# A change to a kernel

A Trainium2 kernel in Tile for eight cores. Each change is traced through the code before it is run; then its result is given, and at the end why.

## The reference

~~~python
import numpy as np
import jax
import jax.numpy as jnp
def _softmax(x, axis=-1):
    return jax.nn.softmax(x, axis=axis)
def _gelu(x):
    return jax.nn.gelu(x, approximate=True)
def _silu(x):
    return jax.nn.silu(x)
def _sigmoid(x):
    return jax.nn.sigmoid(x)
def _layernorm(x, axis=-1, eps=1e-05):
    m = jnp.mean(x, axis=axis, keepdims=True)
    v = jnp.var(x, axis=axis, keepdims=True)
    return (x - m) / jnp.sqrt(v + eps)
def _scatter_add(tgt, idx, src, axis=0):
    return tgt.at[idx].add(src)
def _segment_sum(src, seg, n):
    return jax.ops.segment_sum(src, seg, n)
kernel_name = 'mk_seq_postln_d1_jaxref_r8_f4a712'
def setup_float32(seed: int=0):
    np.random.seed(seed)
    _w = jnp.asarray
    def _L0_attn_setup():
        import jax, jax.numpy as jnp
        import numpy as np
        B, T, DM = (2, 256, 128)
        DH = 128
        NH = DM // DH
        ROTARY_BASE = 10000.0
        def fractional_rope(x, base):
            dh = x.shape[-1]
            rot, skip = jnp.split(x, 2, axis=-1)
            width = rot.shape[-1]
            half = width // 2
            t = rot.shape[-2]
            positions = jnp.arange(t)[:, None]
            dims = jnp.arange(half)
            ang_freqs = jnp.power(base, -dims / half)[None, :]
            radians = positions * ang_freqs
            cos = jnp.cos(radians).astype(x.dtype)
            sin = jnp.sin(radians).astype(x.dtype)
            even, odd = jnp.split(rot, 2, axis=-1)
            r_even = even * cos - odd * sin
            r_odd = even * sin + odd * cos
            return jnp.concatenate([r_even, r_odd, skip], axis=-1)
        key = jax.random.key(0)
        ks = jax.random.split(key, 5)
        scale = (1.0 / DM) ** 0.5
        x = jax.random.normal(ks[0], (B, T, DM), dtype=jnp.float32)
        wq = jax.random.normal(ks[1], (NH, DM, DH), dtype=jnp.float32) * scale
        wk = jax.random.normal(ks[2], (NH, DM, DH), dtype=jnp.float32) * scale
        wv = jax.random.normal(ks[3], (NH, DM, DH), dtype=jnp.float32) * scale
        wo = jax.random.normal(ks[4], (NH * DH, DM), dtype=jnp.float32) * (1.0 / (NH * DH)) ** 0.5
        return {'x': x, 'wq': wq, 'wk': wk, 'wv': wv, 'wo': wo}
    _L0_attn_in = _L0_attn_setup()
    def _L0_ffn_setup():
        import jax, jax.numpy as jnp
        import numpy as np
        def _binarize(w):
            alpha = jax.lax.stop_gradient(jnp.mean(jnp.abs(w), axis=1, keepdims=True))
            bw = alpha * jnp.sign(w)
            return w + jax.lax.stop_gradient(bw - w)
        key = jax.random.key(0)
        k1, k2, k3, k4, k5 = jax.random.split(key, 5)
        D, H = (128, 512)
        x = jax.random.normal(k1, (64, 196, D), dtype=jnp.float32)
        w1 = jax.random.normal(k2, (H, D), dtype=jnp.float32) * 0.02
        b1 = jax.random.normal(k3, (H,), dtype=jnp.float32) * 0.02
        w2 = jax.random.normal(k4, (D, H), dtype=jnp.float32) * 0.02
        b2 = jax.random.normal(k5, (D,), dtype=jnp.float32) * 0.02
        return {'x': x, 'w1': w1, 'b1': b1, 'w2': w2, 'b2': b2}
    _L0_ffn_in = _L0_ffn_setup()
    _d = {'L0_attn_x': _L0_attn_in['x'], 'L0_attn_wq': _L0_attn_in['wq'], 'L0_attn_wk': _L0_attn_in['wk'], 'L0_attn_wv': _L0_attn_in['wv'], 'L0_attn_wo': _L0_attn_in['wo'], 'L0_ffn_w1': _L0_ffn_in['w1'], 'L0_ffn_b1': _L0_ffn_in['b1'], 'L0_ffn_w2': _L0_ffn_in['w2'], 'L0_ffn_b2': _L0_ffn_in['b2']}
    _x0 = _d['L0_attn_x']
    _d['L0_attn_x'] = jax.random.normal(jax.random.fold_in(jax.random.key(0), 1), (8, 1024, 128), dtype=_x0.dtype)
    del _x0
    return _d
def reference_float32(L0_attn_x, L0_attn_wq, L0_attn_wk, L0_attn_wv, L0_attn_wo, L0_ffn_w1, L0_ffn_b1, L0_ffn_w2, L0_ffn_b2):
    def _L0_attn_ref(x, wq, wk, wv, wo):
        import jax, jax.numpy as jnp
        import numpy as np
        B, T, DM = (2, 256, 128)
        DH = 128
        NH = DM // DH
        ROTARY_BASE = 10000.0
        def fractional_rope(x, base):
            dh = x.shape[-1]
            rot, skip = jnp.split(x, 2, axis=-1)
            width = rot.shape[-1]
            half = width // 2
            t = rot.shape[-2]
            positions = jnp.arange(t)[:, None]
            dims = jnp.arange(half)
            ang_freqs = jnp.power(base, -dims / half)[None, :]
            radians = positions * ang_freqs
            cos = jnp.cos(radians).astype(x.dtype)
            sin = jnp.sin(radians).astype(x.dtype)
            even, odd = jnp.split(rot, 2, axis=-1)
            r_even = even * cos - odd * sin
            r_odd = even * sin + odd * cos
            return jnp.concatenate([r_even, r_odd, skip], axis=-1)
        b, t, dm = x.shape
        q = jnp.einsum('btd,hdk->bhtk', x, wq)
        k = jnp.einsum('btd,hdk->bhtk', x, wk)
        v = jnp.einsum('btd,hdk->bhtk', x, wv)
        q = fractional_rope(q, ROTARY_BASE)
        k = fractional_rope(k, ROTARY_BASE)
        inv_sqrt_dh = DH ** (-0.5)
        q = q * inv_sqrt_dh
        k = k * inv_sqrt_dh
        s = jnp.einsum('bhik,bhjk->bhij', q, k)
        i = jnp.arange(t)[:, None]
        j = jnp.arange(t)[None, :]
        mask = jnp.less(i, j).astype(s.dtype)
        s = s - 1e+30 * mask
        p = jax.nn.softmax(s, axis=-1)
        o = jnp.einsum('bhij,bhjv->bihv', p, v)
        o = jnp.reshape(o, (b, t, NH * DH))
        return jnp.einsum('bto,od->btd', o, wo)
    def _L0_ffn_ref(x, w1, b1, w2, b2):
        import jax, jax.numpy as jnp
        import numpy as np
        def _binarize(w):
            alpha = jax.lax.stop_gradient(jnp.mean(jnp.abs(w), axis=1, keepdims=True))
            bw = alpha * jnp.sign(w)
            return w + jax.lax.stop_gradient(bw - w)
        bw1 = _binarize(w1)
        h = jnp.einsum('bsd,hd->bsh', x, bw1) + b1
        h = jax.nn.gelu(h, approximate=False)
        bw2 = _binarize(w2)
        out = jnp.einsum('bsh,dh->bsd', h, bw2) + b2
        return out
    x = L0_attn_x
    x = _layernorm(x + _L0_attn_ref(x, L0_attn_wq, L0_attn_wk, L0_attn_wv, L0_attn_wo), axis=-1)
    x = _layernorm(x + _L0_ffn_ref(x, L0_ffn_w1, L0_ffn_b1, L0_ffn_w2, L0_ffn_b2), axis=-1)
    return x
_drawn_inputs = setup_float32
def setup_float32(seed=0):
    import zlib
    import numpy as np
    out = dict(_drawn_inputs(seed))
    spreads = {}
    factors = {'L0_attn_wq': 6.157, 'L0_attn_wk': 6.087, 'L0_ffn_b1': 8.0, 'L0_ffn_b2': 2.786}
    for name, (base, spread) in spreads.items():
        noise = np.random.default_rng([zlib.crc32(name.encode()), seed]).standard_normal(out[name].shape)
        drawn = base * np.exp(spread * noise) if base else spread * noise
        out[name] = jnp.asarray(drawn.astype(out[name].dtype))
    for name, factor in factors.items():
        out[name] = (out[name] * factor).astype(out[name].dtype)
    return out
def setup_inputs():
    return {k: jnp.asarray(v).astype(jnp.bfloat16) for k, v in setup_float32(0).items()}
def reference(**inputs):
    out = reference_float32(**{k: v.astype(jnp.float32) for k, v in inputs.items()})
    return jax.tree.map(lambda v: v.astype(jnp.bfloat16), out)
~~~

## The kernel

This version passes the check below.

~~~python
import numpy as np
import concourse.bass as bass
import concourse.tile as tile
from concourse import mybir
from concourse.libnrt import (
    CoreAddress,
    get_dma_mask_from_physical,
    logical_to_physical_core_id,
)
F32 = mybir.dt.float32
BF = mybir.dt.bfloat16
ACTF = mybir.ActivationFunctionType
ALU = mybir.AluOpType
AX = mybir.AxisListType
T, D, H = 1024, 128, 512
NB = T // 128
CH = [(0, 256), (256, 256), (512, 256), (768, 256)]
SC = 1.0 / 128.0
RMAX = 1e25
def input_shard_spec():
    return {"L0_attn_x": (("core_a", "core_b", "hbm"), None, None)}
def _tables():
    import ml_dtypes
    bf = ml_dtypes.bfloat16
    freqs = np.power(10000.0, -np.arange(32) / 32.0)
    rad = np.arange(T)[None, :] * freqs[:, None]
    c, s = np.cos(rad), np.sin(rad)
    cos = np.concatenate([c, c, c, c], axis=0)
    sin = np.concatenate([-s, s, -s, s], axis=0)
    rope = np.stack([cos, sin], axis=1).astype(bf)
    return rope
def kernel(tc, ins, outs):
    nc = tc.nc
    E = mybir.EngineType
    rope_np = _tables()
    rope_d = nc.inline_tensor(rope_np, name="ropetab")
    with (
        tc.sbuf_pool(name="cst", bufs=1) as cst,
        tc.sbuf_pool(name="wrk", bufs=4) as wrk,
        tc.psum_pool(name="ps", bufs=1) as ps,
    ):
        recv = [cst.tile([128, 8, tn // 128, D], BF, name=f"recv{i}") for i, (_, tn) in enumerate(CH)]
        with tc.manual_schedule(engines={E.PE, E.DVE, E.Activation, E.Pool, E.SP}):
            k = _Kernel(tc, nc, ins, outs[0], cst, wrk, ps, recv, rope_d)
            k.load()
            with tc.collective(replica_groups=[list(range(8))], shared_outs=[r[:] for r in recv], sems=len(CH) + 1) as cc:
                k.cc = cc
                k.run()
class _Kernel:
    def __init__(self, tc, nc, ins, out, cst, wrk, ps, recv, rope_d):
        self.tc, self.nc, self.ins, self.out = tc, nc, ins, out
        self.cst, self.wrk, self.ps, self.recv = cst, wrk, ps, recv
        self.rope_d = rope_d
        self.z, self.mv, self.rs = {}, {}, {}
        self.pab, self.P = {}, {}
        self.bufs = {}
        self.ob = []
    def sb(self, name, shape, dt=BF):
        t = self.cst.tile(shape, dt, name=name)
        setattr(self, name, t)
        return t
    def obank(self, name):
        t = self.ps.tile([128, 512], F32, tag="o", bufs=2, name=name)
        self.ob.append(t)
        return t
    def buf(self, name, shape, dt):
        if name not in self.bufs:
            self.bufs[name] = self.cst.tile(shape, dt, name=name)
        return self.bufs[name]
    def mid(self, name, dt=F32):
        return self.ps.tile([128, 512], dt, tag="mid", bufs=6, name=name)
    def load(self):
        nc, ins, sb = self.nc, self.ins, self.sb
        ones = sb("ones", [128, 128])
        nc.vector.memset(ones[:], 1.0)
        warm = sb("warm", [128, 512])
        nc.vector.memset(warm[:], 0.0)
        nhalf = sb("nhalf", [128, 8], F32)
        nc.vector.memset(nhalf[:], -0.5)
        x, xf = sb("x", [128, NB, D]), sb("xf", [128, 2, 4, D])
        xr = ins["L0_attn_x"].rearrange("o (n p) d -> p (o n) d", p=128)
        xfr = ins["L0_attn_x"].rearrange("o (c p n) d -> p (o c) n d", c=2, p=128)
        wqk = sb("wqk", [128, 4, 64])
        rope = sb("rope", [128, 2, T])
        wv, wo = sb("wv", [128, 128]), sb("wo", [128, 128])
        w1, w2 = sb("w1", [128, 4, 128]), sb("w2", [128, 512])
        b1, b2 = sb("b1", [128, 4]), sb("b2", [128, 1])
        nc.sync.dma_start(out=xf[:, 0], in_=xfr[:, 0])
        nc.scalar.dma_start(out=wqk[:, 0:4:3, :], in_=ins["L0_attn_wq"][0].rearrange("m (a e) -> m a e", a=2))
        nc.sync.dma_start(out=wqk[:, 1:3, :], in_=ins["L0_attn_wk"][0].rearrange("m (a e) -> m a e", a=2))
        nc.scalar.dma_start(out=rope[:, 0, 0:512], in_=self.rope_d[:, 0, 0:512])
        nc.sync.dma_start(out=rope[:, 1, 0:512], in_=self.rope_d[:, 1, 0:512])
        nc.sync.dma_start(out=xf[:, 1], in_=xfr[:, 1])
        nc.sync.dma_start(out=wv[:], in_=ins["L0_attn_wv"][0])
        nc.sync.dma_start(out=wo[:], in_=ins["L0_attn_wo"][:, :])
        nc.sync.dma_start(out=rope[:, :, 512:1024], in_=self.rope_d[:, :, 512:1024])
        nc.sync.dma_start(out=b1[:], in_=ins["L0_ffn_b1"].rearrange("(p c) -> p c", c=4))
        nc.sync.dma_start(out=b2[:], in_=ins["L0_ffn_b2"].rearrange("(d o) -> d o", o=1))
        nc.sync.dma_start(out=x[:], in_=xr)
        for n, sh in (("xT", [128, T]), ("QT", [128, T]), ("KT", [128, T]), ("V", [128, NB, 132]), ("x1T", [128, T]),
                      ("wsw", [128, 2, 64]), ("wvT", [128, 128]), ("wvo", [128, 128]), ("cen", [128, 128]), ("cen2", [128, 128]),
                      ("s1", [128, 4, 128]), ("s2", [128, 512]), ("w1T", [128, 4, 128]), ("w2T", [128, 4, 128]),
                      ("ident", [128, 128]), ("mask", [128, 128]), ("maskT", [128, 128]), ("zero", [128, 128]), ("resT", [128, 128]),
                      ("res", [128, 128]), ("s1d", [128, 4, 128]), ("junk", [128, 512])):
            sb(n, sh)
        self.C = self.cen[:]
        sb("a1", [128, 4], F32)
        sb("a2", [128, 1], F32)
        sb("rl", [128, 8], F32)
        sb("rlc", [128, 8], F32)
        sb("ok", [128, 8])
        sb("flag", [1, 1], mybir.dt.int32)
        sb("PT", [128, NB, T])
        self.G = [sb(f"G{i}", [128, 4, tn]) for i, (_, tn) in enumerate(CH)]
        self.y = [sb(f"y{i}", [128, tn // 128, D]) for i, (_, tn) in enumerate(CH)]
        g = nc.gpsimd
        g.affine_select(out=self.ident[:], in_=ones[:], pattern=[[-1, 128]], compare_op=ALU.is_equal, fill=0.0, base=0, channel_multiplier=1)
        g.dma_start(out=w1[:], in_=ins["L0_ffn_w1"].rearrange("(p c) d -> p c d", c=4))
        g.dma_start(out=w2[:], in_=ins["L0_ffn_w2"][:, :])
        g.memset(self.zero[:], 0.0)
        g.affine_select(out=self.mask[:], in_=self.zero[:], pattern=[[-1, 128]], compare_op=ALU.is_ge, fill=-1e30, base=0, channel_multiplier=1)
        g.affine_select(out=self.maskT[:], in_=self.zero[:], pattern=[[1, 128]], compare_op=ALU.is_ge, fill=-1e30, base=0, channel_multiplier=-1)
        g.tensor_scalar(out=self.C, in0=self.ident[:], scalar1=-1.0 / 128, scalar2=None, op0=ALU.add)
        g.memset(self.V[:, :, 128:129], 1.0)
        for pr in range(4):
            g.memset(self.buf(f"x1{pr}", [128, 2, 128], BF)[:, :, 127:128], 1.0)
        g.tensor_copy(self.wsw[:, :, 0:32], wqk[:, 0:2, 32:64])
        g.tensor_copy(self.wsw[:, :, 32:64], wqk[:, 0:2, 0:32])
        g.affine_select(out=self.resT[:], in_=self.ident[:], pattern=[[0, 128]], compare_op=ALU.is_gt, fill=-1.0, base=127, channel_multiplier=-1)
    def copy(self, eng, dst, src):
        {"a": self.nc.scalar.copy, "v": self.nc.vector.tensor_copy, "g": self.nc.gpsimd.tensor_copy}[eng](dst, src)
    def xtrans(self, c):
        self.P["xT", c] = [self.mid(f"xT_p{c}{h}", BF) for h in range(2)]
        for k in range(4):
            p = self.P["xT", c][k // 2]
            self.nc.tensor.transpose(p[:, k % 2 * 128:(k % 2 + 1) * 128], self.xf[:, c, k, :], self.ident[:])
    def xtcopy(self, c, h):
        dst = self.xT[:, c * 512:(c + 1) * 512].rearrange("d (p n) -> d n p", n=4)
        self.copy("va"[h], dst[:, h * 2:h * 2 + 2, :], self.P["xT", c][h][:, 0:256].rearrange("d (n p) -> d n p", n=2))
    def projmm(self, c):
        nc = self.nc
        xs = self.xT[:, c * 512:(c + 1) * 512]
        a, b, pc = self.mid(f"pa{c}"), self.mid(f"pb{c}"), self.mid(f"pc{c}")
        mms = [(a, self.wqk[:, 0:2, :]), (b, self.wsw[:, :, :]), (pc, self.wqk[:, 2:4, :])]
        for p, w in mms if c == 0 else (mms[2], mms[0]):
            nc.tensor.matmul(p[:], lhsT=w, rhs=xs, start=True, stop=True)
        t = self.wrk.tile([128, 2, 512], BF, name="t12", bufs=2)
        self.pab[c] = (a, b, pc, t)
    def projswap(self, c):
        self.nc.tensor.matmul(self.pab[c][1][:], lhsT=self.wsw[:, :, :], rhs=self.xT[:, c * 512:(c + 1) * 512], start=True, stop=True)
    def ropemul(self, c, u):
        cs = slice(c * 512, (c + 1) * 512)
        self.nc.vector.tensor_tensor(out=self.pab[c][3][:, u, :], in0=self.pab[c][u][:, 0:512], in1=self.rope[:, u, cs], op=ALU.mult)
    def ropeadd(self, c, eng, dst, p0):
        t = self.pab[c][3]
        eng.tensor_tensor(out=dst[0:64, c * 512:(c + 1) * 512], in0=t[p0:p0 + 64, 0, :], in1=t[p0:p0 + 64, 1, :], op=ALU.add)
    def skip(self, c, u, eng="a"):
        cs = slice(c * 512, (c + 1) * 512)
        dst = (self.KT, self.QT)[u]
        (self.nc.scalar.copy if eng == "a" else self.nc.vector.tensor_copy)(dst[64:128, cs], self.pab[c][2][u * 64:u * 64 + 64, :])
    def wv_trans(self):
        p = self.mid("wT_p", BF)
        self.nc.tensor.transpose(p[:, 0:128], self.wv[:], self.ident[:])
        self.nc.scalar.copy(self.wvT[:], p[:, 0:128])
    def wvo_mm(self):
        p = self.mid("wvo_p")
        self.nc.tensor.matmul(p[:, 0:128], lhsT=self.wvT[:], rhs=self.wo[:], start=True, stop=True)
        self.nc.scalar.copy(self.wvo[:], p[:, 0:128])
    def vproj(self, c):
        pv = self.mid(f"pv{c}")
        for k in range(4):
            b = c * 4 + k
            self.nc.tensor.matmul(pv[:, k * 128:(k + 1) * 128], lhsT=self.xT[:, b * 128:(b + 1) * 128], rhs=self.wvo[:], start=True, stop=True)
        self.P["v", c] = pv
    def vcopy(self, c, eng):
        self.copy(eng, self.V[:, c * 4:(c + 1) * 4, 0:128], self.P["v", c][:].rearrange("p (k d) -> p k d", k=4))
    def w_load_prep(self):
        nc, g = self.nc, self.nc.gpsimd
        nc.scalar.activation(self.s1[:], self.w1[:], ACTF.Sign)
        nc.scalar.activation(self.s2[:], self.w2[:], ACTF.Sign)
        nc.scalar.activation(self.junk[:], self.w2[:], ACTF.Abs, accum_out=self.a2[:])
        nc.vector.tensor_reduce(out=self.a1[:], in_=self.w1[:], axis=AX.X, op=ALU.add, apply_absolute_value=True)
        g.tensor_tensor(out=self.s1d[:], in0=self.s1[:], in1=self.s1[:, :, 127:128].to_broadcast([128, 4, 128]), op=ALU.subtract)
        g.tensor_scalar(out=self.a1[:], in0=self.a1[:], scalar1=1.0 / 128, scalar2=None, op0=ALU.mult)
        g.tensor_tensor(out=self.s1[:], in0=self.s1d[:], in1=self.a1[:].unsqueeze(2).to_broadcast([128, 4, 128]), op=ALU.mult)
        g.tensor_scalar(out=self.a2[:], in0=self.a2[:], scalar1=1.0 / 512, scalar2=None, op0=ALU.mult)
        g.tensor_scalar(out=self.cen2[:], in0=self.cen[:], scalar1=self.a2[:, 0:1], scalar2=None, op0=ALU.mult)
        g.tensor_copy(self.s1[:, :, 127:128], self.b1[:].unsqueeze(2))
        g.tensor_copy(self.resT[:, 127:128], self.b2[:])
    def w1_trans(self):
        p = self.P["w1"] = self.mid("w1T_p", BF)
        for k in range(4):
            self.nc.tensor.transpose(p[:, k * 128:(k + 1) * 128], self.s1[:, k, :], self.ident[:])
    def w2_trans(self):
        p = self.P["w2"] = self.mid("w2T_p")
        s2v = self.s2[:].rearrange("d (p c) -> d c p", c=4)
        for k in range(4):
            self.nc.tensor.matmul(p[:, k * 128:(k + 1) * 128], lhsT=s2v[:, k, :], rhs=self.cen2[:], start=True, stop=True)
    def res_mm(self):
        p = self.P["res"] = self.mid("res_p")
        self.nc.tensor.matmul(p[:, 0:128], lhsT=self.resT[:], rhs=self.C, start=True, stop=True)
    def probs(self, c, j):
        nc = self.nc
        q0 = max(c * 512, j * 128)
        n = (c + 1) * 512 - q0
        st = self.mid(f"st{c}_{j}")
        diag = j >= c * 4
        nc.tensor.matmul(st[:, 0:n], lhsT=self.KT[:, j * 128:(j + 1) * 128], rhs=self.QT[:, q0:q0 + n], start=True, stop=not diag)
        if diag:
            nc.tensor.matmul(st[:, 0:128], lhsT=self.ident[:], rhs=self.maskT[:], start=False, stop=True)
        self.P["st", c, j] = (st, q0, n)
    def exps(self, c, j):
        st, q0, n = self.P["st", c, j]
        self.nc.scalar.activation(self.PT[:, j, q0:q0 + n], st[:, 0:n], ACTF.Exp, scale=SC)
    def values(self, pr, exact=False, us=(0, 1)):
        nc = self.nc
        if 0 in us:
            O = (self.f[1] if exact else self.obank(f"O{pr}"))[:, 0:264].rearrange("p (u d) -> p u d", u=2)
            self.P["O", pr] = O
        O = self.P["O", pr]
        for u in us:
            b = pr * 2 + u
            for j in range(b + 1):
                nc.tensor.matmul(O[:, u, 0:129], lhsT=self.PT[:, j, b * 128:(b + 1) * 128], rhs=self.V[:, j, 0:129], start=(j == 0), stop=(j == b))
    def resid(self, pr):
        self.recip(pr)
        self.merge(pr)
    def recip(self, pr):
        O = self.P["O", pr]
        self.nc.vector.reciprocal(self.rl[:, pr * 2:pr * 2 + 2], O[:, :, 128:129].rearrange("p u o -> p (u o)"))
    def merge(self, pr, us=(0, 1)):
        nc = self.nc
        O = self.P["O", pr]
        z = self.z[pr] = self.buf(f"z{pr}", [128, 2, 128], BF)
        for u in us:
            b = pr * 2 + u
            nc.vector.scalar_tensor_tensor(out=z[:, u, :], in0=O[:, u, 0:128], scalar=self.rl[:, b:b + 1], in1=self.x[:, b, :], op0=ALU.mult, op1=ALU.add)
    def stat1(self, pr):
        self.bn1(pr)
        self.aggr(self.mv[pr], self.P["st6", pr])
        self.power(self.mv[pr], self.rs[pr])
    def pair(self, name):
        return self.buf(f"mv{name}", [128, 2, 2], F32), self.buf(f"rs{name}", [128, 2], F32)
    def bn1(self, pr):
        st6 = self.P["st6", pr] = self.buf(f"st6{pr}", [128, 2, 6], F32)
        self.mv[pr], self.rs[pr] = self.pair(f"a{pr}")
        for u in range(2):
            self.nc.vector.bn_stats(st6[:, u, :], self.z[pr][:, u, :])
    def aggr(self, mv, st6):
        for u in range(2):
            self.nc.vector.bn_aggr(mv[:, u, :], st6[:, u, :])
    def power(self, mv, rs):
        self.nc.gpsimd.tensor_scalar(out=rs[:], in0=mv[:, :, 1], scalar1=1e-5, scalar2=None, op0=ALU.add)
        self.nc.gpsimd.tensor_tensor(out=rs[:], in0=rs[:], in1=self.nhalf[:, 0:2], op=ALU.pow)
    def eps_v(self, mv, rs):
        self.nc.vector.tensor_scalar(out=rs[:], in0=mv[:, :, 1], scalar1=1e-5, scalar2=None, op0=ALU.add)
    def power_p(self, rs):
        self.nc.gpsimd.tensor_tensor(out=rs[:], in0=rs[:], in1=self.nhalf[:, 0:2], op=ALU.pow)
    def norm1(self, pr, eng=None, us=(0, 1)):
        eng = eng or self.nc.vector
        x1 = self.P["x1", pr] = self.buf(f"x1{pr}", [128, 2, 128], BF)
        for u in us:
            eng.tensor_scalar(out=x1[:, u, 0:127], in0=self.z[pr][:, u, 0:127], scalar1=self.mv[pr][:, u, 0:1], scalar2=self.rs[pr][:, u:u + 1], op0=ALU.subtract, op1=ALU.mult)
    def xpose1(self, pr):
        for u in range(2):
            self.nc.tensor.transpose(self.px[:, u * 128:(u + 1) * 128], self.P["x1", pr][:, u, :], self.ident[:])
    def x1copy(self, pr, eng):
        self.copy(eng, self.x1T[:, pr * 256:(pr + 1) * 256], self.px[:, 0:256])
    def guard_clamp(self):
        self.nc.vector.tensor_scalar(out=self.rlc[:], in0=self.rl[:], scalar1=1.0 / RMAX, scalar2=RMAX, op0=ALU.max, op1=ALU.min)
    def guard_ok(self):
        self.nc.vector.tensor_tensor(out=self.ok[:], in0=self.rlc[:], in1=self.rl[:], op=ALU.is_equal)
    def guard_count(self):
        p = self.P["cnt"] = self.f[1][:, 384:385]
        for b in range(NB):
            self.nc.tensor.matmul(p[:, 0:1], lhsT=self.ones[:], rhs=self.ok[:, b:b + 1], start=(b == 0), stop=(b == NB - 1))
    def guard_flag(self):
        self.nc.vector.tensor_scalar(out=self.flag[:], in0=self.P["cnt"][0:1, 0:1], scalar1=float(T), scalar2=None, op0=ALU.not_equal)
    def guard_load(self):
        self.redo = self.nc.values_load(self.flag[0:1, 0:1])
    def finish(self):
        with self.tc.If(self.redo != 0, preferred_fallthrough_block=False) as cmp:
            self.exact()
        with cmp.Else():
            self.tail()
    def exact(self):
        for pr in range(4):
            self.exact_probs(pr * 2)
            self.exact_probs(pr * 2 + 1)
            self.values(pr, exact=True)
            self.resid(pr)
            self.stat1(pr)
            self.norm1(pr)
            self.xpose1(pr)
            self.x1copy(pr, "v")
        for ci in range(4):
            self.ffn1(ci, self.H[ci % 2 * 2:ci % 2 * 2 + 2])
            self.gelu(ci)
            self.ffn2(ci)
            self.stat2(ci)
            self.norm2(ci)
            self.send(ci)
    def tail(self):
        self.cc.rebase()
        self.x1copy(2, "a")
        self.ffn1(2, self.H[0:2])
        self.gelu(2)
        self.norm2(0)
        self.send(0)
        self.bn2(1)
        self.power(self.P["mvs", 1], self.P["r", 1])
        self.norm1(3)
        self.xpose1(3)
        self.x1copy(3, "v")
        self.ffn2(2)
        self.ffn1(3, self.H[2:4])
        self.gelu(3)
        self.norm2(1)
        self.send(1)
        self.stat2(2)
        self.ffn2(3)
        self.stat2(3)
        self.norm2(2)
        self.send(2)
        self.norm2(3)
        self.send(3)
    def exact_probs(self, b):
        nc = self.nc
        qs = slice(b * 128, (b + 1) * 128)
        groups = [(j0, min(j0 + 4, b + 1)) for j0 in range(0, b + 1, 4)]
        nm = self.buf(f"nm{b % 2}", [128, 2], F32)
        for gi, (j0, j1) in enumerate(groups):
            n = (j1 - j0) * 128
            S = self.H[gi]
            last = j1 == b + 1
            nc.tensor.matmul(S[:, 0:n], lhsT=self.QT[:, qs], rhs=self.KT[:, j0 * 128:j1 * 128], start=True, stop=not last)
            if last:
                nc.tensor.matmul(S[:, n - 128:n], lhsT=self.ident[:], rhs=self.mask[:], start=False, stop=True)
            nc.vector.tensor_reduce(out=nm[:, gi:gi + 1], in_=S[:, 0:n], axis=AX.X, op=ALU.max, negate=True)
        if len(groups) == 2:
            nc.vector.tensor_tensor(out=nm[:, 0:1], in0=nm[:, 0:1], in1=nm[:, 1:2], op=ALU.min)
        dg = self.buf(f"dg{b % 2}", [128, 128], BF)
        nc.vector.tensor_scalar(out=dg[:], in0=self.ident[:], scalar1=nm[:, 0:1], scalar2=None, op0=ALU.mult)
        for j0, j1 in groups:
            n = j1 - j0
            st = self.H[2 + j0 // 4]
            for j in range(j0, j1):
                js = slice((j - j0) * 128, (j - j0 + 1) * 128)
                nc.tensor.matmul(st[:, js], lhsT=self.KT[:, j * 128:(j + 1) * 128], rhs=self.QT[:, qs], start=(j == j0), stop=False)
                if j == b:
                    nc.tensor.matmul(st[:, js], lhsT=self.ident[:], rhs=self.maskT[:], start=False, stop=False)
            nc.tensor.matmul(st[:, 0:n * 128], lhsT=self.ones[:], rhs=dg[:].unsqueeze(1).to_broadcast([128, n, 128]), start=False, stop=True)
            nc.scalar.activation(self.PT[:, j0:j1, qs], st[:, 0:n * 128].rearrange("p (j q) -> p j q", q=128), ACTF.Exp, scale=SC)
    def ffn1(self, ci, H=None):
        t0, tn = CH[ci]
        for half in range(2):
            hp = self.P["h", ci, half] = H[half] if H else self.mid(f"h{ci}_{half}")
            for q in range(2):
                self.nc.tensor.matmul(hp[:, q * tn:(q + 1) * tn], lhsT=self.w1T[:, half * 2 + q, :], rhs=self.x1T[:, t0:t0 + tn], start=True, stop=True)
    def gelu(self, ci, halves=(0, 1)):
        t0, tn = CH[ci]
        for half in halves:
            hp = self.P["h", ci, half]
            self.nc.scalar.activation(self.G[ci][:, half * 2:half * 2 + 2, :], hp[:, 0:2 * tn].rearrange("p (q t) -> p q t", q=2), ACTF.Gelu)
    def ffn2(self, ci, part=(0, 1)):
        nc = self.nc
        t0, tn = CH[ci]
        nb = tn // 128
        xv = self.x1T[:, t0:t0 + tn].rearrange("d (p n) -> d n p", n=nb)
        f = self.P["f", ci] = self.f[ci % 2]
        if 0 in part:
            for n in range(nb):
                nc.tensor.matmul(f[:, n * 128:(n + 1) * 128], lhsT=xv[:, n, :], rhs=self.res[:], start=(n == 0), stop=False)
        for cp in range(4):
            if cp // 2 not in part:
                continue
            gv = self.G[ci][:, cp, :].rearrange("h (p n) -> h n p", n=nb)
            for n in range(nb):
                nc.tensor.matmul(f[:, n * 128:(n + 1) * 128], lhsT=gv[:, n, :], rhs=self.w2T[:, cp, :], start=False, stop=(cp == 3 and n == nb - 1))
    def stat2(self, ci):
        self.bn2(ci)
        self.power(self.P["mvs", ci], self.P["r", ci])
    def bn2(self, ci):
        f = self.P["f", ci]
        st6 = self.buf(f"st6b{ci}", [128, 2, 6], F32)
        self.P["mvs", ci], self.P["r", ci] = self.pair(f"b{ci}")
        for n in range(2):
            self.nc.vector.bn_stats(st6[:, n, :], f[:, n * 128:(n + 1) * 128])
        self.aggr(self.P["mvs", ci], st6)
    def norm2(self, ci):
        t0, tn = CH[ci]
        nb = tn // 128
        self.nc.vector.tensor_tensor(out=self.y[ci][:], in0=self.P["f", ci][:, 0:tn].rearrange("p (n d) -> p n d", n=nb), in1=self.P["r", ci][:, 0:nb].unsqueeze(2).to_broadcast([128, nb, 128]), op=ALU.mult)
    def send(self, ci):
        t0, tn = CH[ci]
        _send(self.tc, self.nc, self.cc, self.cc.sems[ci], self.cc.sems[len(CH)], self.recv[ci], self.y[ci], self.out, t0, tn)
    def keep_warm(self, n):
        p = self.mid("idle_p")
        for i in range(n):
            self.nc.tensor.matmul(p[:], lhsT=self.warm[:, 0:128], rhs=self.warm[:], start=True, stop=True)
    def run(self):
        nc = self.nc
        wp = self.mid("warm_p")
        for i in range(4):
            nc.tensor.matmul(wp[:], lhsT=self.warm[:, 0:128], rhs=self.warm[:], start=True, stop=True)
        v, g = nc.vector, nc.gpsimd
        self.xtrans(0)
        nc.tensor.matmul(wp[:], lhsT=self.warm[:, 0:128], rhs=self.warm[:], start=True, stop=True)
        self.xtcopy(0, 0)
        self.xtcopy(0, 1)
        self.w_load_prep()
        self.projmm(0)
        self.ropemul(0, 0)
        self.ropemul(0, 1)
        self.xtrans(1)
        self.skip(0, 0)
        self.xtcopy(1, 0)
        self.xtcopy(1, 1)
        self.wv_trans()
        self.skip(0, 1)
        self.ropeadd(0, v, self.QT, 0)
        self.ropeadd(0, v, self.KT, 64)
        self.projmm(1)
        self.ropemul(1, 0)
        self.wvo_mm()
        self.skip(1, 1)
        self.probs(0, 0)
        self.exps(0, 0)
        self.projswap(1)
        self.ropemul(1, 1)
        self.ropeadd(1, g, self.KT, 64)
        self.ropeadd(1, v, self.QT, 0)
        self.vproj(0)
        self.probs(0, 1)
        self.exps(0, 1)
        self.vcopy(0, "a")
        self.w1_trans()
        self.probs(0, 2)
        self.exps(0, 2)
        self.probs(0, 3)
        self.exps(0, 3)
        self.probs(1, 0)
        self.exps(1, 0)
        self.skip(1, 0, "v")
        self.copy("v", self.w1T[:], self.P["w1"][:, 0:512].rearrange("p (k d) -> p k d", k=4))
        self.probs(1, 1)
        self.exps(1, 1)
        self.values(0)
        self.resid(0)
        self.probs(1, 2)
        self.exps(1, 2)
        self.stat1(0)
        self.probs(1, 3)
        self.exps(1, 3)
        self.values(1)
        self.resid(1)
        self.probs(1, 4)
        self.exps(1, 4)
        self.stat1(1)
        self.vproj(1)
        self.vcopy(1, "a")
        for j in range(5, 8):
            self.probs(1, j)
            self.exps(1, j)
        self.w2_trans()
        self.copy("a", self.w2T[:], self.P["w2"][:, 0:512].rearrange("p (k d) -> p k d", k=4))
        self.res_mm()
        self.norm1(0)
        self.copy("v", self.res[:], self.P["res"][:, 0:128])
        self.norm1(1, g, us=(0,))
        self.values(2)
        self.recip(2)
        self.px = self.mid("px", BF)
        self.xpose1(0)
        self.x1copy(0, "v")
        self.merge(2)
        self.norm1(1, v, us=(1,))
        self.values(3, us=(0,))
        self.H = [self.mid(f"H{i}") for i in range(4)]
        self.ffn1(0, self.H[0:2])
        self.gelu(0)
        self.values(3, us=(1,))
        self.f = self.ob[2:4]
        self.stat1(2)
        self.recip(3)
        self.merge(3, (0,))
        self.guard_clamp()
        self.merge(3, (1,))
        self.guard_ok()
        self.xpose1(1)
        self.x1copy(1, "a")
        self.ffn2(0)
        self.ffn1(1, self.H[2:4])
        self.guard_count()
        self.gelu(1)
        self.bn1(3)
        self.bn2(0)
        self.aggr(self.mv[3], self.P["st6", 3])
        self.eps_v(self.P["mvs", 0], self.P["r", 0])
        self.power_p(self.P["r", 0])
        self.guard_flag()
        self.norm1(2, us=(0,))
        self.eps_v(self.mv[3], self.rs[3])
        self.power_p(self.rs[3])
        self.norm1(2, us=(1,))
        self.ffn2(1, (0,))
        self.xpose1(2)
        self.ffn2(1, (1,))
        self.guard_load()
        self.finish()
def _send(tc, nc, cc, sem, sent, recv, y, out, t0, tn):
    nb = tn // 128
    for arm in tc.SwitchCoreId([mybir.EngineType.Pool, mybir.EngineType.SP], n=128):
        rank = arm.logical % 8
        base = arm.logical - rank
        node = arm.node_id_4
        def phys(r):
            return logical_to_physical_core_id(base + r, node)
        dst = CoreAddress.from_physical(phys(0))
        if rank != 0:
            mask = get_dma_mask_from_physical(phys(rank), phys(0))
            cc.remote_dma(
                recv[:, rank, :, :], y[:], remote_sem=sem, pid=dst.pnc, routing_id=dst.rid,
                dma_engine_mask=mask, local_sem=sent,
            )
            if t0 == CH[-1][0]:
                cc.wait_inc(sent, len(CH) * mask.bit_count(), block_collective=True)
        else:
            inc = sum(get_dma_mask_from_physical(phys(r), phys(0)).bit_count() for r in range(1, 8))
            o = out[:, t0:t0 + tn, :].rearrange("r (p n) d -> p r (n d)", n=nb)
            nc.sync.dma_start(out=o[:, 0, :], in_=y[:].rearrange("p n d -> p (n d)"))
            if t0 == 0:
                cc.wait_entry_barrier(synchronizes=[])
            cc.wait_inc(sem, inc, acquire=[recv[:]])
            nc.sync.dma_start(out=o[:, 1:8, :], in_=recv[:, 1:8, :, :].rearrange("p r n d -> p r (n d)"))
~~~

## The check

Each version is built for the chip and then run in the instruction-level simulator with its race detector on. The run must end, and the outputs must be finite and agree with the reference within bounds. A version can fail by a data race, a semaphore race, a deadlock, NaN or inf, wrong values, a read of memory that it has not written, or a refusal by the build. The simulator fills memory that was never written with NaN and refuses most reads of bytes that still belong to an earlier tile. Tile gives a tile its slot at its first write; tiles of one tag take their slots in the order in which the code first writes them, while other ready work may be reordered; a deadlock over slots is found when the kernel is built. The race detector takes semaphore waits and drains, with what follows from them, as order. Queue order serves between TensorE's matmuls and transposes, except in the row-tile case below; on another engine it does not order a compute instruction's write after an earlier compute instruction's read, whatever the distance. It also counts as data races, when nothing orders them, two engines on one PSUM bank and 32-partition quadrant, reads included; two matmuls from different row tiles of one tiling mode into one bank and quadrant; and two Pool instructions in which different Q7 cores both read or both write the same 16 partitions, the cores being counted from each operand's start partition. A wait on an engine's compute instruction covers its earlier compute instructions. Most reads of SBUF or PSUM bytes last written under another tensor's name are refused, padding included.

## Change 1, to the kernel above

~~~diff
--- before.py
+++ after.py
@@ -302,26 +302,14 @@
             self.send(ci)
     def tail(self):
         self.cc.rebase()
-        self.x1copy(2, "a")
-        self.ffn1(2, self.H[0:2])
-        self.gelu(2)
-        self.norm2(0)
         self.send(0)
-        self.bn2(1)
         self.power(self.P["mvs", 1], self.P["r", 1])
-        self.norm1(3)
-        self.xpose1(3)
-        self.x1copy(3, "v")
-        self.ffn2(2)
-        self.ffn1(3, self.H[2:4])
-        self.gelu(3)
         self.norm2(1)
         self.send(1)
         self.stat2(2)
-        self.ffn2(3)
-        self.stat2(3)
         self.norm2(2)
         self.send(2)
+        self.stat2(3)
         self.norm2(3)
         self.send(3)
     def exact_probs(self, b):
@@ -492,20 +480,32 @@
         self.ffn2(0)
         self.ffn1(1, self.H[2:4])
         self.guard_count()
-        self.gelu(1)
+        self.gelu(1, (0,))
         self.bn1(3)
+        self.aggr(self.mv[3], self.P["st6", 3])
+        self.power(self.mv[3], self.rs[3])
+        self.norm1(2)
+        self.ffn2(1, (0,))
+        self.xpose1(2)
+        self.x1copy(2, "a")
+        self.gelu(1, (1,))
+        self.ffn1(2, self.H[0:2])
+        self.gelu(2, (0,))
+        self.ffn2(1, (1,))
         self.bn2(0)
-        self.aggr(self.mv[3], self.P["st6", 3])
+        self.guard_flag()
         self.eps_v(self.P["mvs", 0], self.P["r", 0])
         self.power_p(self.P["r", 0])
-        self.guard_flag()
-        self.norm1(2, us=(0,))
-        self.eps_v(self.mv[3], self.rs[3])
-        self.power_p(self.rs[3])
-        self.norm1(2, us=(1,))
-        self.ffn2(1, (0,))
-        self.xpose1(2)
-        self.ffn2(1, (1,))
+        self.norm1(3)
+        self.xpose1(3)
+        self.x1copy(3, "a")
+        self.gelu(2, (1,))
+        self.norm2(0)
+        self.bn2(1)
+        self.ffn1(3, self.H[2:4])
+        self.gelu(3)
+        self.ffn2(2)
+        self.ffn2(3)
         self.guard_load()
         self.finish()
 def _send(tc, nc, cc, sem, sent, recv, y, out, t0, tn):
~~~

### Trace

1. Inventory, in diff order.
 - Hunk 1, `tail`: removes `x1copy(2)`, `ffn1(2)`, `gelu(2)`, `norm2(0)`, `bn2(1)`, `norm1(3)`, `xpose1(3)`, `x1copy(3)`, `ffn2(2)`, `ffn1(3)`, `gelu(3)` and `ffn2(3)`. It keeps `send(0)`, `power(1)`, `norm2(1)`, `send(1)`, `stat2(2)`, `norm2(2)`, `send(2)`, and moves `stat2(3)` behind `send(2)`.
 - Hunk 2, end of `run`: `gelu(1)` is split in halves. Block 3's variance power becomes a Pool pair. `norm1(2)` is whole. `guard_flag` moves behind `ffn2(1, (1,))` and `bn2(0)`. All removed blocks reappear here, ahead of `guard_load`.
 - Buffers, among others: `px`, `H[0..3]`, `f[0]`, `f[1]`, `G[2]`, `G[3]`, `x1T`, `y[0]`, `z3`, `flag`. No new tile, tag, shape or semaphore.

2. `px`, one bank shared by all pairs. `xpose1(2)` writes `px[:, 0:256]`, `x1copy(2, "a")` reads it, `xpose1(3)` writes it again, `x1copy(3, "a")` reads it. Does a transpose overwrite an uncopied pair? In the written order each copy stands before the next transpose, and Tile tracks the write after a read and places its semaphore. `x1T` columns 512:768 and 768:1024 are separate. Closed by `self.x1copy(2, "a")` preceding `self.xpose1(3)`.

3. `H` banks. `ffn1(2, self.H[0:2])` overwrites what `gelu(0)` read, and that was issued far earlier. `ffn1(3, self.H[2:4])` overwrites what `gelu(1, (0,))` and `gelu(1, (1,))` read; both stand earlier. `gelu(2, (0,))` reads H0 and `gelu(2, (1,))` reads H1, and nothing in this arm writes them again. `P["h", 2, half]` and `P["h", 3, half]` are set by `ffn1` before each `gelu`. Closed.

4. Deadlock, by engine queues.
 - ScalarE order: gelu(1,0), x1copy(2), gelu(1,1), gelu(2,0), x1copy(3), gelu(2,1), gelu(3).
 - TensorE order: ffn2(0), ffn1(1), count, ffn2(1,0), xpose1(2), ffn1(2), ffn2(1,1), xpose1(3), ffn1(3), ffn2(2), ffn2(3).
 - `ffn2(1, (0,))` needs gelu(1,0), which is first on ScalarE. `ffn1(2)` needs x1copy(2), which needs xpose1(2). `ffn2(1, (1,))` needs gelu(1,1). xpose1(3) needs `norm1(3)` on VectorE, which needs `power(self.mv[3], ...)` on Pool, which needs the `aggr` above it.
 - `ffn2(2)` needs `norm2(0)` on VectorE. That needs `power_p` of pair 0, fed by `eps_v`, itself after `guard_flag`, which needs the count matmuls.
 
 Every arrow points to something earlier in the written order, so no cycle appears. No tile of tag `mid` or `o` is first written here, so no slot wait is added.

5. `guard_flag` after later writes to its bank. The count sits in `self.f[1][:, 384:385]`. `ffn2(1, (0,))` issues `start=(n == 0)` into columns 0:128 of the same bank before the flag reads column 384. Is the count lost? The Trainium skill's PSUM page says that such a start clears the written bits over the 2 KiB bank and not the data. The bytes at column 384 therefore stay at 1024, and no matmul of `ffn2` names that column, since its columns are 0:256. The VectorE read against TensorE writes of that bank is serialized by Tile's bank tracker. For the next group, `ffn2(3)` stands after `guard_flag`. The flag is right.

6. Which arm runs? `ok` is 1 where `rlc == rl`. Score spread is about 6.16·6.09·√128/128, near 3.3, so the exponential sums stay far from 1e25 and from its inverse. The count is 128·8 = 1024 = `float(T)`, `not_equal` gives 0, and `cmp.Else()` with `tail` runs. `exact`, which recomputes each `f` and normalises it at once, does not rescue the result.

7. Bank `f[0]`. Writers are `ffn2(0)`, then `ffn2(2)`, by `self.f[ci % 2]`. Readers of chunk 0: `bn2(0)` and `norm2(0)`. Both precede `ffn2(2)` in `run`, so chunk 0 reaches `y[0]` before the overwrite. Readers of chunk 2: `stat2(2)` and `norm2(2)` in `tail`, with no write to `f[0]` in between. Chunks 0 and 2 are intact. The send of `y[0]` in `tail` reads bytes written by `norm2(0)` under the same name.

8. Bank `f[1]`. Writers are `ffn2(1)` (both parts), then `ffn2(3)`, since 3 % 2 = 1. Readers of chunk 1: `bn2(1)`, which produces `mvs` and runs before `ffn2(3)`, and `norm2(1)`. Where is `norm2(1)`? It was left in `tail`:
 `self.power(self.P["mvs", 1], self.P["r", 1])`, `self.norm2(1)`.
 The write now stands in `run`: `self.ffn2(2)`, `self.ffn2(3)`, `self.guard_load()`, `self.finish()`.
 Before the change `tail` had `norm2(1)`, `send(1)`, `stat2(2)`, then `ffn2(3)`; the read came first.

9. Followed with numbers. `ffn2(3)` at n = 0 issues a matmul with `start=True` into `f[1][:, 0:128]`: the bits of the bank clear and the block is overwritten. At n = 1 the flag is False into columns 128:256; those bits were just cleared, so it overwrites too. The eight `w2T` matmuls accumulate, and the last has `stop=True`. Columns 0:256 of `f[1]` now hold chunk 3's residual plus FFN, tokens 768 to 1023, and nothing of chunk 1.
 Then `norm2(1)` computes `y[1] = P["f", 1][:, 0:256] * P["r", 1]`. `P["f", 1]` is the same tile object as `P["f", 3]`; no second copy exists. The scale comes from chunk 1's statistics, taken by `bn2(1)` earlier.

10. Could tracking hold `ffn2(3)` until `norm2(1)`? Dependencies follow the traced order. `norm2(1)` is traced after `ffn2(3)`, so it becomes a read after write on the new data. It also lies inside the `Else` block, behind `guard_load`, and cannot be pulled ahead. The order is well defined, so no race is raised. The name of the tile is unchanged, so no stale-tile refusal arises either.

11. Size of the error. `y[1]` feeds `send(1)` and lands in output tokens 256:512 of all eight sequences. The values are chunk 3 rows scaled by a reciprocal deviation of the wrong row: finite, near unit size, unrelated to the reference. A quarter of the output is wrong, far beyond rounding.

12. Chunk 3 itself: `stat2(3)` after `send(2)` reads `f[1]`, still chunk 3's data, and `norm2(3)` follows it. Correct. The order of sends, 0 to 3, the `cc.sems[ci]` used by each and `cc.rebase()` as the first line of `tail` are unchanged, so no increment or wait moves between semaphores.

13. Operand legality of the moved pieces. `power` on Pool touches only the SBUF tiles `mv` and `rs`, and `x1copy(3, "a")` is a ScalarE read of PSUM, which is allowed. `gelu(1, (0,))` and `gelu(1, (1,))` split on separate banks. Nothing here for the build to refuse.

14. Weighing. Queues, banks and semaphores hold. The one fault is the overwrite of `f[1]` by `ffn2(3)` ahead of `norm2(1)`, certain on every schedule because it follows the written order. The forecast is a run that ends with finite but wrong values in tokens 256 to 511.

Verdict before the run: it gives wrong values (chance of passing: 3 in 100).

### Result

The version gave wrong values.

~~~text
AssertionError: relative error 7.058101e-01 > 2e-2
assert 0.7058101316655183 < 0.02
~~~

## Trying a fix

Steps 8 to 11 found this fault. The relative error 7.058101e-01 against 2e-2 fits step 11: one quarter of the rows unrelated to the reference gives about √(2/4) = 0.707. `norm2(1)` and its `power` must precede `ffn2(3)`; moving them into `run` keeps the hoisting.

~~~diff
--- before.py
+++ after.py
@@ -304,6 +304,4 @@
         self.cc.rebase()
         self.send(0)
-        self.power(self.P["mvs", 1], self.P["r", 1])
-        self.norm2(1)
         self.send(1)
         self.stat2(2)
@@ -503,4 +501,6 @@
         self.norm2(0)
         self.bn2(1)
+        self.power(self.P["mvs", 1], self.P["r", 1])
+        self.norm2(1)
         self.ffn1(3, self.H[2:4])
         self.gelu(3)
~~~

`norm2(1)` now reads `f[1]` before `ffn2(3)` is traced, so Tile makes that overwrite wait for the read. The scale comes from `power` right behind `bn2(1)`, and nothing writes `y[1]` between there and `send(1)` in `tail`. No tile, bank or semaphore is added, and the waits all point backwards. The error matches one wrong quarter, which leaves little room for a second value fault; a race is the remaining risk. Chance of passing: 93 in 100.

The patched version passed the check.

The run confirms the order as a whole: `power` and `norm2(1)` ahead of `ffn2(3)`, checked in the simulator and not on a chip. It tests neither moved line alone. The patch cures the fault by keeping chunk 1's read before the overwrite, and leaves the hoisting whole. It gives up freedom for `ffn2(3)`, which now waits for that read. In change 1, moving `self.ffn2(3)` back into `tail`, between `self.norm2(1)` and `self.stat2(3)`, should mend it too; that was not run.

## Why change 1 failed

A PSUM tile that two chunks share in the same columns may take the later chunk's first matmul only once the earlier chunk's last reader has been traced. The rule comes from the code, in `f = self.P["f", ci] = self.f[ci % 2]`, and Tile's dependencies follow the written order. In the first kernel `self.norm2(1)` stood before `self.ffn2(3)` in `tail`. Change 1 moved `self.ffn2(3)` into `run` and left `self.norm2(1)` in `tail`, so `norm2(1)` read chunk 3's data.

A chip would give the wrong values too: the dependencies themselves enforce the wrong order.

The trace in hindsight. The forecast was right. Steps 8 to 10 decided it, and they hold. Recounts agree: eight `w2T` matmuls in `ffn2(3)`, a count of 128 × 8 = 1024, a score spread near 3.3, and the engine orders of step 4. The first result bears out step 4 for that run: it got as far as comparing finite values. It also fits step 6's choice of the `Else` arm, since `exact` would have normalised each chunk at once. The patched version keeps the count of step 5 in `f[1]` and passed, so that count was harmless. Step 13 is wrong in one detail: `power` also reads `nhalf`. That is an SBUF tile too, so its conclusion stands. No second fault showed.

To carry over. When work is moved ahead of a branch while its consumers stay inside, list for each reused PSUM tile (here index `ci % 2`) the last reader of the old contents, and check that it still precedes the first write of the new contents.
